# A change to a kernel

A Trainium2 kernel in raw Bass. Each change is traced through the code before it is run; then its result is given, and at the end why.

## The inputs

The reference program's inputs, by name, type and shape:

~~~text
x: float32 [4, 512, 512]
ctx_512: float32 [4, 512, 128]
mask_SxS2_bk1: bool [512, 512]
mask_BxS2_bf0: bool [4, 512]
L0_xattn_Wq: float32 [128, 128]
L0_xattn_bq: float32 [128]
L0_xattn_Wk: float32 [128, 128]
L0_xattn_bk: float32 [128]
L0_ffn_router_w: float32 [512, 8]
L0_ffn_gate_up_w: float32 [8, 512, 512]
L0_ffn_down_w: float32 [8, 256, 512]
L0_ffn_shared_gate_w: float32 [512, 256]
L0_ffn_shared_up_w: float32 [512, 256]
L0_ffn_shared_down_w: float32 [256, 512]
~~~

## The kernel

This version passes the check below. Parts that the changes do not touch are left out, as marked.

~~~python
import numpy as np
import concourse.bass as bass
from concourse import mybir
from contextlib import ExitStack
P = 128
B, S, D, H = 4, 512, 512, 128
T = B * S
TILES = T // P
RT = S // P
# ... lines 10 to 16 stand in the diff
SCALING = float(H) ** -0.5
BIG = 3e38
MASKED = -1e30
# ... lines 20 to 27 stand in the diff
    out_t = out.rearrange("(t p) d -> t p d", p=P)
    xn_dram = nc.dram_tensor("xn_rows", (T, D), f32, kind="Internal").ap()
    xn_t = xn_dram.rearrange("(t p) d -> t p d", p=P)
    stack = ExitStack()
    with stack:
        def sb(name, shape, dt=f32):
            return stack.enter_context(nc.sbuf_tensor(name, shape, dt))
        def sem(name):
# ... lines 36 to 67 stand in the diff
        mv2 = sb("mv2", [P, SLOTS, 2])
        ve1 = sb("ve1", [P, SLOTS])
        ve2 = sb("ve2", [P, SLOTS])
        rstd1 = sb("rstd1", [P, SLOTS])
        rstd2 = sb("rstd2", [P, SLOTS])
# ... lines 73 to 87 stand in the diff
        jscatter = sb("jscatter", [P, ROUTED], i32)
        gidx = sb("gidx", [P, SLOTS, 1], i32)
# ... lines 90 to 92 left out
        def old(name_, shape):
            n = int(np.prod(shape[1:]))
            at, spare[0] = spare[0], spare[0] + n
            letters = "abc"[:len(shape) - 1]
# ... lines 97 to 130 stand in the diff
        hole = sb("hole", [P, ROUTED])
        jf = sb("jf", [P, ROUTED])
        bank = [stack.enter_context(nc.psum_tensor(f"bank{i}", [P, 512], f32)) for i in range(8)]
        ps_score = bank[0:2]
        ps_xnT = bank[2:4]
        ps_logit = bank[4]
# ... lines 137 to 152 stand in the diff
        wT_ps, wT_ready, ctxT_ps, ctxT_ready, proj_ps, proj_ready = (
            sem("wT_ps"), sem("wT_ready"), sem("ctxT_ps"), sem("ctxT_ready"), sem("proj_ps"), sem("proj_ready"))
        bq_ready = sem("bq_ready")
        q_ready, score_ps, xstat, bn1_s, bn2_s, ve1_s, ve2_s = (
            sem("q_ready"), sem("score_ps"), sem("xstat"), sem("bn1_s"), sem("bn2_s"), sem("ve1_s"), sem("ve2_s"))
        rstd1_s, rstd2_s, pen_s, raw_s, max_s, nbias_s, exp_s, rinv_s, x2_s, mv2_s, xn_s = (
# ... lines 159 to 167 stand in the diff
        consts_s, prob_s, G_s, R_s, OB_s = sem("consts_s"), sem("prob_s"), sem("G_s"), sem("R_s"), sem("OB_s")
        rsum_s, rsraw_s = sem("rsum_s"), sem("rsraw_s")
        gidx_s, sidx_s = sem("gidx_s"), sem("sidx_s")
        pool_step, dve_step = sem("pool_step"), sem("dve_step")
        first_table = sem("first_table")
        block = stack.enter_context(nc.Block())
        def shift(q, r, by):
            return q + (r + by) // SLOTS, (r + by) % SLOTS
        def before(engine, value):
            if not isinstance(value, int):
                value = engine.snap(engine.to_reg(value))
                engine.wait_ge(c_pool, 1)
            return value
        def num(q, r):
            return SLOTS * q + r
# ... lines 183 to 201 stand in the diff
                sp.dma_start(out_t[t], x2[:, r, :]).then_inc(st_x2[r], 16)
                if not last:
# ... lines 204 to 214 stand in the diff
                    sp.wait_ge(st_x2[r], 16 * B)
                else:
                    sp.wait_ge(y_s, n - SLOTS + 1)
                    sp.wait_ge(jxT_ps, n - SLOTS + 1)
                sp.wait_ge(st_xn[r], 16 * B)
                sp.dma_start(xg[:, r, :], xn_t[n]).then_inc(ld_xg[r], 16)
                sp.dma_start(x2[:, r, :], out_t[n]).then_inc(ld_x2[r], 16)
            def shared_store(q, r):
                n = num(q, r)
                sp.wait_ge(y_s, n + 1)
# ... lines 225 to 236 stand in the diff
            def then(ins):
                steps[0] += 1
# ... lines 239 to 244 left out
            g.memset(ones[:], 1.0)
            g.memset(mhalf[:], -0.5).then_inc(c_pool, 1)
# ... lines 247 to 256 stand in the diff
            pool.wait_ge(pen_ready0, 2)
            def penalty(q, r):
                if not (isinstance(q, int) and q == 0):
                    pool.wait_ge(max_s, before(pool, num(q, r) - SLOTS + 1))
                g.tensor_tensor(pen[:, r, :], mask_pen[:, r, :], kpad_pen[:, q, :], ALU.add).then_inc(pen_s, 1)
            def inv_std(q, r, stat_s, mv, ve, ve_s, rstd, rstd_s):
                t = num(q, r)
                pool.wait_ge(stat_s, before(pool, t + 1))
# ... lines 265 to 270 stand in the diff
                    inv_std(nq, nr, xstat, mv1, ve1, ve1_s, rstd1, rstd1_s)
                    penalty(nq, nr)
# ... lines 273 to 280 stand in the diff
            with pool.Fori(1, B - 1) as b:
                for r in range(RT):
# ... lines 283 to 292 left out
            iota(idx8, [[0, TILES], [-1, E]], E, 0).then_inc(first_table, 1)
# ... lines 294 to 296 left out
            iota(iota1[:], [[1, P]], 1, 0)
            iota(pidx[:], [[0, 1]], T + 1, 1)
            then(g.memset(triangle[:], 1.0))
            g.affine_select(out=triangle[:], in_=triangle[:], compare_op=ALU.is_gt, fill=0.0, base=0,
                            pattern=[[1, P]], channel_multiplier=-1).then_inc(consts_s, 1)
            pool.wait_ge(G_s, 1)
            pool.wait_ge(prob_s, 1)
            then(g.tensor_tensor(R[:, :, 0], G[:, :, 0:ROUTED], G[:, :, 1:NG], ALU.subtract))
            then(g.tensor_tensor(R[:, :, 1], R[:, :, 0],
                                 prob[:].rearrange("p k t -> p (k t)").unsqueeze(2).to_broadcast([P, K * TILES, ROUTED]),
                                 ALU.mult))
            g.tensor_tensor(R[:, :, 0], R[:, :, 0],
                            tok1[:].rearrange("p k t -> p (k t)").unsqueeze(2).to_broadcast([P, K * TILES, ROUTED]),
                            ALU.mult).then_inc(R_s, 1)
            pool.wait_ge(table_s, 1)
            def gather(q, r):
                n = num(q, r)
                pool.wait_ge(jxT_ps, before(pool, n - SLOTS + 1))
                g.tensor_copy(gidx[:, r, :], jgather[:, bass.ds(n - TILES, 1)]).then_inc(gidx_s, 1)
                pool.wait_ge(gidx_s, before(pool, n - TILES + 1))
                g.indirect_dma_start(
                    out=xg[:, r, :], out_offset=None, in_=xn_dram,
                    in_offset=bass.IndirectOffsetOnAxis(ap=gidx[:, r, :], axis=0),
                    bounds_check=T - 1).then_inc(gt_xg[r], 16)
            def scatter(q, r, after_scatter=True):
                n = num(q, r)
                g.tensor_copy(sidx[:, r, :], jscatter[:, bass.ds(n - TILES, 1)]).then_inc(sidx_s, 1)
                pool.wait_ge(sidx_s, before(pool, n - TILES + 1))
                pool.wait_ge(y_s, before(pool, n + 1))
                if after_scatter:
                    pq, pr = shift(q, r, -1)
                    pool.wait_ge(add_y[pr], before(pool, 16 * (pq - J0 + 1)))
                g.indirect_dma_start(
                    out=out, out_offset=bass.IndirectOffsetOnAxis(ap=sidx[:, r, :], axis=0),
                    in_=y[:, r, :], in_offset=None, bounds_check=T + P - 1, compute_op=ALU.add).then_inc(add_y[r], 16)
            for r in range(SLOTS):
                gather(J0, r)
            for r in range(SLOTS):
                pool.wait_ge(st_y[r], 16 * J0)
# ... lines 336 to 350 left out
            for r in range(SLOTS):
                pool.wait_ge(add_y[r], 16 * (QL + (1 if r < ROUTED % SLOTS else 0)))
        @block.scalar
        def _(act):
            a = nc.scalar
            act.dma_start(mask_in[:], mask.rearrange("(r p) s -> p r s", p=P)).then_inc(ld_mask, 16)
            act.dma_start(kpad_in[:].rearrange("p b s -> p (b s)"),
                          kpad.rearrange("b s -> (b s)").partition_broadcast(P)).then_inc(ld_mask, 16)
            act.wait_ge(ld_small, 64)
            a.mul(bqk[:, 0:1], bqk[:, 0:1], SCALING).then_inc(bq_ready, 1)
            act.wait_ge(wT_ps, 1)
            a.copy(wqkT[:].rearrange("p w o -> p (w o)"), ps_proj[0][:, 0:2 * H]).then_inc(wT_ready, 1)
            act.wait_ge(bq_ready, 1)
            for b in range(B):
                act.wait_ge(ctxT_ps, b + 1)
                a.copy(ctxT[:, b % 2, :], ps_ctxT[:]).then_inc(ctxT_ready, 1)
# ... lines 367 to 370 left out
            def q_copy(q, r):
# ... lines 372 to 374 left out
                a.copy(q_tile[:, r, :], qT[:, bass.ds(P * t, P)]).then_inc(q_ready, 1)
            def expo(q, r):
                t = num(q, r)
                act.wait_ge(nbias_s, t + 1)
                a.activation(sc[:, r, :], sc[:, r, :], ACT.Exp, bias=nbias[:, r:r + 1], scale=rstd1[:, r:r + 1],
                             accum_out=rowsum[:, r:r + 1]).then_inc(exp_s, 1)
            def xnT_copy(q, r):
# ... lines 382 to 387 stand in the diff
                if not early(tq):
# ... lines 389 to 398 stand in the diff
                for d in range(RT):
                    step(*shift(b, LAG, d))
            for t in range(TILES - LAG, TILES):
                step(t // RT, t % RT, drop_q=True)
            xnT_copy(B - 1, RT - 2)
# ... lines 404 to 490 stand in the diff
                if not (isinstance(q, int) and q == 0):
                    dve.wait_ge(st_xn[r], 16 * q)
                    dve.wait_ge(xnT_ps, t - SLOTS + 1)
# ... lines 494 to 509 stand in the diff
                for d in range(RT):
# ... lines 511 to 518 stand in the diff
                steps[0] += 1
                ins.then_inc(dve_step, 1)
# ... lines 521 to 523 left out
            def choose():
                dve.wait_ge(first_table, 1)
                dve.wait_ge(lg_s, 1)
                src = lg[:]
                for k in range(K):
# ... lines 529 to 533 left out
                    if k == 0:
                        then(v.scalar_tensor_tensor(lg2, oh[:, 0], -BIG, lg[:], ALU.mult, ALU.add))
                        src = lg2
                v.tensor_scalar(top[:], top[:], -88.0, BIG, ALU.max, ALU.min).then_inc(top_s, 1)
                v.tensor_tensor(ohs[:], oh[:, 0], oh[:, 1], ALU.add).then_inc(oh_s, 1)
            def count():
# ... lines 540 to 543 left out
                v.reciprocal(prob[:], prob[:]).then_inc(prob_s, 1)
# ... lines 545 to 566 left out
            def job_of_choice():
                then(v.tensor_tensor(G, wide(slots, [P, K * TILES, NG]),
                                     a128[:].unsqueeze(1).to_broadcast([P, K * TILES, NG]), ALU.is_ge))
                v.tensor_reduce(acol[:], G[:, :, 1:NG], X, ALU.add).then_inc(G_s, 1)
                dve.wait_ge(G_s, 1)
                then(v.scalar_tensor_tensor(bcol[:], acol[:], -float(P), slots, ALU.mult, ALU.add))
            def row_of_choice(half):
                c0, c1 = half * TILES, (half + 1) * TILES
                v.tensor_tensor(OB[:, c0:c1], iota1[:].unsqueeze(1).to_broadcast([P, TILES, P]),
                                wide(bcol[:, c0:c1], [P, TILES, P]), ALU.is_equal).then_inc(OB_s, 1)
            def job_experts():
                then(v.tensor_scalar(ntile[:, 0], ntile[:, 3], float(P), 1.0, ALU.mult, ALU.add))
# ... lines 579 to 585 stand in the diff
                v.tensor_scalar(jgather[:], amap[:, 0], -1.0, 0.0, ALU.add, ALU.max)
# ... lines 587 to 605 stand in the diff
                if isinstance(q, int) and 0 < q <= J0:
                    dve.wait_ge(st_y[r], 16 * q)
                elif not isinstance(q, int) or q > J0:
                    dve.wait_ge(add_y[r], 16 * (q - J0))
                if shared:
                    dve.wait_ge(ld_x2[r], 16 * (q + 1))
# ... lines 612 to 624 stand in the diff
            count()
            job_step(0, 3, shared=True)
# ... lines 627 to 630 left out
            row_of_choice(0)
            job_step(1, 2, shared=True)
# ... lines 633 to 657 stand in the diff
            tn = nc.tensor
            pe.wait_ge(c_pool, 1)
            pe.wait_ge(ld_small, 64)
            for w in range(2):
                last = tn.transpose(ps_proj[0][:, w * H:(w + 1) * H], wqk[:, w, :], ident[:])
            last.then_inc(wT_ps, 1)
            pe.wait_ge(ld_ctx, 16)
            for b in range(B):
                if b:
                    pe.wait_ge(ctxT_ready, b)
                for r in range(RT):
                    last = tn.transpose(ps_ctxT[:, r * P:(r + 1) * P], ctx_in[:, b * RT + r, :], ident[:])
                last.then_inc(ctxT_ps, 1)
# ... lines 671 to 673 left out
                for w in range(2):
                    if b:
                        pe.wait_ge(proj_ready, 2 * b - 1 + w)
                    tn.matmul(ps_proj[w][:], wqkT[:, w, :], ctxT[:, b % 2, :], start=True, stop=True).then_inc(proj_ps, 1)
            pe.wait_ge(proj_ready, 2 * B)
            pe.wait_ge(ld_rw, 16)
            def scores(q, r):
                t = num(q, r)
                pe.wait_ge(q_ready, t + 1)
                if not (isinstance(q, int) and num(q, r) < 2):
                    pe.wait_ge(raw_s, t - 1)
                tn.matmul(ps_score[r % 2][:], q_tile[:, r, :], kT[:, bass.ds(S * q, S)], start=True,
                          stop=True).then_inc(score_ps, 1)
            def xn_transpose(q, r):
# ... lines 688 to 691 left out
                for k in range(KC):
                    last = tn.transpose(ps_xnT[r % 2][:, k * P:(k + 1) * P], xn[:, r, k * P:(k + 1) * P], ident[:])
                last.then_inc(xnT_ps, 1)
            def logits(q, r):
                t = num(q, r)
                pe.wait_ge(xnT_ready, t + 1)
                for k in range(KC):
                    last = tn.matmul(ps_logit[:, bass.ds(E * t, E)], xT[:, r % 2, k, :], rw[:, k, :],
                                     start=(k == 0), stop=(k == KC - 1))
                last.then_inc(logit_ps, 1)
            def step(q, r, last=False):
                if not last:
                    scores(*shift(q, r, 1))
                pq, pr = shift(q, r, -2)
# ... lines 706 to 719 left out
            def x_transpose(q, r):
                n = num(q, r)
                if isinstance(q, int) and q < J0:
# ... lines 723 to 760 stand in the diff
                if not early(pq):
                    h_transpose(pq, pr)
                gate_up(q, r)
                if not last:
                    x_transpose(*shift(q, r, 1))
                if not early(pq):
                    down(pq, pr)
# ... lines 768 to 774 stand in the diff
            pe.wait_ge(oh_s, 1)
            tn.matmul(ps_rank[:, 0:TILES * E], triangle[:], ohs[:].rearrange("p t e -> p (t e)"), start=True, stop=True)
# ... lines 777 to 782 left out
            for i in range(K * TILES):
                last = tn.matmul(ps_map[:, 0:2 * ROUTED], OB[:, i, :], R[:, i].rearrange("p a j -> p (a j)"),
                                 start=(i == 0), stop=(i == K * TILES - 1))
            last.then_inc(map_ps, 1)
# ... lines 787 to 794 stand in the diff
                    job_step(q, r)
            for r in range(JOBS % SLOTS):
# ... lines 797 to 800 left out
        'L0_xattn_bk', 'L0_ffn_router_w', 'L0_ffn_gate_up_w', 'L0_ffn_down_w', 'L0_ffn_shared_gate_w',
        'L0_ffn_shared_up_w', 'L0_ffn_shared_down_w']
# ... lines 803 to 809 stand in the diff
        arrays[f"in_{name}"] = a
        args.append(nc.dram_tensor(f"in_{name}", a.shape, mybir.dt.from_np(a.dtype), kind="ExternalInput").ap())
# ... lines 812 to 815 left out
~~~

## The check

Each version is built for the chip and then run in the instruction-level simulator with its race detector on. The run must end, and the outputs must be finite and agree with the reference within bounds. A version can fail by a data race, a semaphore race, a deadlock, NaN or inf, wrong values, a read of memory that it has not written, or a refusal by the build. The simulator fills memory that was never written with NaN and refuses most reads of bytes that still belong to an earlier tile. The race detector takes semaphore waits and drains, with what follows from them, as order. Queue order serves between TensorE's matmuls and transposes, except in the row-tile case below; on another engine it does not order a compute instruction's write after an earlier compute instruction's read, whatever the distance. It also counts as data races, when nothing orders them, two engines on one PSUM bank and 32-partition quadrant, reads included; two matmuls from different row tiles of one tiling mode into one bank and quadrant; and two Pool instructions in which different Q7 cores both read or both write the same 16 partitions, the cores being counted from each operand's start partition. A wait on an engine's compute instruction covers its earlier compute instructions. Most reads of SBUF or PSUM bytes last written under another tensor's name are refused, padding included.

## Change 1, to the kernel above

~~~diff
--- before.py
+++ after.py
@@ -10,7 +10,9 @@
 KC = D // P
 E, K, I = 8, 2, 256
 IC = I // P
-SHARED = E
+SHARED = 0
+LATE = E // 2 + 2
+CH = 2
 ROUTED = (K * T + E * (P - 1)) // P
 JOBS = TILES + ROUTED
 EPS = 1e-5
@@ -20,8 +22,10 @@
 LAG = 2
 HEAD = RT + LAG
 LOOP_END = B - 1
+SCRATCH = 2048
 SLOTS = 4
 def build(nc, x, ctx, mask, kpad, wq, bq, wk, bk, router_w, gate_up_w, down_w, sg_w, su_w, sd_w, out):
+    f32r = mybir.dt.float32r
     f32, bf16, i32, u8 = mybir.dt.float32, mybir.dt.bfloat16, mybir.dt.int32, mybir.dt.uint8
     ALU, ACT, X = mybir.AluOpType, mybir.ActivationFunctionType, mybir.AxisListType.X
     x_t = x.rearrange("b (r p) d -> (b r) p d", p=P)
@@ -36,32 +40,53 @@
             return stack.enter_context(nc.semaphore(name))
         def sems(name, n=SLOTS):
             return [sem(f"{name}{i}") for i in range(n)]
-        gu = sb("gu", [P, E + 1, KC, 2 * I])
-        dn = sb("dn", [P, E + 1, IC, D])
+        LN = E + 1 - LATE
+        under = ExitStack()
+        def u(name, shape, dt=f32):
+            return under.enter_context(nc.sbuf_tensor(name, shape, dt))
+        u("gu_hi_head", [P, LATE, KC, 2 * I])
+        qkT = u("qkT", [P, 2 * T])
+        ctx_in = u("ctx_in", [P, TILES, H])
+        u("dn_hi_head", [P, LATE, IC, D])
+        ctxT = u("ctxT", [P, 2, S])
+        mask_in = u("mask_in", [P, RT, S], u8)
+        kpad_in = u("kpad_in", [P, B, S], u8)
+        q_tile = u("q_tile", [P, SLOTS, P])
+        u("dn_hi_rest", [P, LN * IC * D - 2 * S - (RT + B) * S // 4 - SLOTS * P])
+        u("gu_lo_head", [P, LATE, KC, 2 * I], bf16)
+        pens = u("pens", [P, RT + B + SLOTS, S], bf16)
+        u("dn_lo_head", [P, LATE, IC, D], bf16)
+        wqk = u("wqk", [P, 2, H])
+        wqkT = u("wqkT", [P, 2, H])
+        oh = u("oh", [P, K, TILES, E])
+        ohs = u("ohs", [P, TILES, E])
+        triangle = u("triangle", [P, P])
+        iota1 = u("iota1", [P, P])
+        u("dn_lo_rest", [P, LN * IC * D - 4 * H - 2 * K * TILES * E - 2 * TILES * E - 4 * P], bf16)
+        xT = u("xT", [P, 2, KC, P])
+        xn = u("xn", [P, SLOTS, D])
+        under.close()
+        gu_hi = sb("gu_hi", [P, E + 1, KC, 2 * I], f32r)
+        dn_hi = sb("dn_hi", [P, E + 1, IC, D], f32r)
+        gu_lo = sb("gu_lo", [P, E + 1, KC, 2 * I], bf16)
+        dn_lo = sb("dn_lo", [P, E + 1, IC, D], bf16)
+        x_hi = sb("x_hi", [P, 2, KC, P], f32r)
+        x_lo = sb("x_lo", [P, 2, KC, P], f32r)
+        h_lo = sb("h_lo", [P, 2, IC, P], f32r)
+        x_bf = sb("x_bf", [P, 2, KC, P], bf16)
+        mask_pen = pens[:, 0:RT]
+        kpad_pen = pens[:, RT:RT + B]
+        pen = pens[:, RT + B:]
+        qT = qkT[:, 0:T]
+        kT = qkT[:, T:2 * T]
+        stage = sb("stage", [P, 3, CH, D])
         rw = sb("rw", [P, KC, E])
-        wqk = sb("wqk", [P, 2, H])
-        wqkT = sb("wqkT", [P, 2, H])
         bqk = sb("bqk", [P, 2])
         ident = sb("ident", [P, P])
         ones = sb("ones", [P, P])
-        triangle = sb("triangle", [P, P])
-        ctx_all = sb("ctx_all", [P, TILES * H + 2 * S])
-        ctx_in = ctx_all[:, 0:TILES * H].rearrange("p (t h) -> p t h", h=H)
-        ctxT = ctx_all[:, TILES * H:].rearrange("p (a s) -> p a s", a=2)
-        qkT = sb("qkT", [P, 2 * T])
-        qT = qkT[:, 0:T]
-        kT = qkT[:, T:2 * T]
-        q_tile = sb("q_tile", [P, SLOTS, P])
-        mask_in = sb("mask_in", [P, RT, S], u8)
-        kpad_in = sb("kpad_in", [P, B, S], u8)
-        pens = sb("pens", [P, RT + B + SLOTS, S], bf16)
-        mask_pen = pens[:, 0:RT]
-        kpad_pen = pens[:, RT:RT + B]
-        pen = pens[:, RT + B:]
         xin = sb("xin", [P, SLOTS, D])
         sc = sb("sc", [P, SLOTS, S])
         x2 = sb("x2", [P, SLOTS, D])
-        xn = sb("xn", [P, SLOTS, D])
         bn1 = sb("bn1", [P, SLOTS, 6])
         mv1 = sb("mv1", [P, SLOTS, 2])
         bn2 = sb("bn2", [P, SLOTS, 6])
@@ -73,15 +98,13 @@
         rowmax = sb("rowmax", [P, SLOTS])
         nbias = sb("nbias", [P, SLOTS])
         rowsum = sb("rowsum", [P, SLOTS])
-        rsraw = sb("rsraw", [P, SLOTS])
         rinv = sb("rinv", [P, SLOTS])
         mhalf = sb("mhalf", [P, 1])
         xg = sc
-        xT = sb("xT", [P, 2, KC, P])
-        sg = sb("sg", [P, 2, I])
+        y = xin
         h = sb("h", [P, 2, I])
-        hT = sb("hT", [P, 2, IC, P])
-        y = xin
+        h_hi = sb("h_hi", [P, 2, IC, P], f32r)
+        h_bf = sb("h_bf", [P, 2, IC, P], bf16)
         jprob = sb("jprob", [P, JOBS])
         jexpert = sb("jexpert", [P, JOBS], i32)
         jgather = sb("jgather", [P, ROUTED], i32)
@@ -97,34 +120,32 @@
             return pens[:].rearrange("p r s -> p (r s)").bitcast(f32)[:, at:at + n].rearrange(
                 f"p ({' '.join(letters)}) -> p {' '.join(letters)}", **dict(zip(letters[1:], shape[2:])))
         G = old("G", [P, K * TILES, NG])
-        lg = sb("lg", [P, TILES, E])
         eq = old("eq", [P, TILES, E])
         key = old("key", [P, TILES, E])
         lg2 = old("lg2", [P, TILES, E])
-        oh = sb("oh", [P, K, TILES, E])
-        ohs = sb("ohs", [P, TILES, E])
+        idx8 = old("idx8", [P, TILES, E])
+        rank = old("rank", [P, 2, TILES, E])
+        cum = old("cum", [P, 2, TILES, E])
+        k128 = old("k128", [P, E, TILES])
+        cmp = old("cmp", [P, E, TILES])
+        place = old("place", [P, TILES, E])
+        ecmp = old("ecmp", [P, ROUTED, E])
+        lg = sb("lg", [P, TILES, E])
         top = sb("top", [P, K, TILES])
         best = sb("best", [P, TILES])
         prob = sb("prob", [P, K, TILES])
         pexp = sb("pexp", [P, K, TILES])
-        idx8 = old("idx8", [P, TILES, E])
-        rank = old("rank", [P, 2, TILES, E])
-        cum = old("cum", [P, 2, TILES, E])
         cnt = sb("cnt", [P, E])
-        k128 = old("k128", [P, E, TILES])
-        cmp = old("cmp", [P, E, TILES])
         ntile = sb("ntile", [P, 4, E])
-        place = old("place", [P, TILES, E])
         slot1 = sb("slot1", [P, K, TILES])
         base = sb("base", [P, E])
         a128 = sb("a128", [P, NG])
-        R = ctx_all[:, 0:K * TILES * 2 * ROUTED].rearrange("p (c m a) -> p c m a", m=2, a=ROUTED)
         acol = sb("acol", [P, K * TILES])
         bcol = sb("bcol", [P, K * TILES])
         tok1 = sb("tok1", [P, K, TILES])
-        iota1 = sb("iota1", [P, P])
         OB = qkT[:].rearrange("p (c j) -> p c j", j=P)
-        ecmp = sb("ecmp", [P, ROUTED, E])
+        R = stage[:].rearrange("p s c d -> p (s c d)")[:, 0:K * TILES * 2 * ROUTED].rearrange(
+            "p (c m a) -> p c m a", m=2, a=ROUTED)
         efl = sb("efl", [P, ROUTED])
         amap = sb("amap", [P, 2, ROUTED])
         pidx = sb("pidx", [P, 1])
@@ -137,16 +158,18 @@
         ps_ctxT = bank[7]
         ps_proj = bank[5:7]
         ps_g = bank[0:2]
-        ps_xT = bank[2]
+        ps_xT = [bank[2], bank[7]]
         ps_hT = bank[3]
         ps_y = bank[5:7]
         ps_rank = bank[4]
-        ps_map = bank[7]
-        ld_ctx, ld_small, ld_mask, ld_rw, ld_ws, ld_w = sem("ld_ctx"), sem("ld_small"), sem("ld_mask"), sem("ld_rw"), sem("ld_ws"), sem("ld_w")
+        ps_map = bank[4]
+        ld_ctx, ld_small, ld_mask, ld_rw = sem("ld_ctx"), sem("ld_small"), sem("ld_mask"), sem("ld_rw")
         ld_x, st_x2, st_xn = sems("ld_x"), sems("st_x2"), sems("st_xn")
         ld_xg, ld_x2, st_y = sems("ld_xg"), sems("ld_x2"), sems("st_y")
         gt_xg, add_y = sems("gt_xg"), sems("add_y")
         st_trash = sem("st_trash")
+        ld_st = sems("ld_st", 3)
+        hi_s, lo_s = sem("hi_s"), sem("lo_s")
         c_pool = sem("c_pool")
         c_zero = sem("c_zero")
         pen_ready0 = sem("pen_ready0")
@@ -159,9 +182,9 @@
             sem("rstd1_s"), sem("rstd2_s"), sem("pen_s"), sem("raw_s"), sem("max_s"), sem("nbias_s"), sem("exp_s"),
             sem("rinv_s"), sem("x2_s"), sem("mv2_s"), sem("xn_s"))
         xnT_ps, xnT_ready, logit_ps = sem("xnT_ps"), sem("xnT_ready"), sem("logit_ps")
-        jxT_ps, jxT_s, g_ps, silu_s, h_s, hT_ps, hT_s, y_ps, y_s = (
-            sem("jxT_ps"), sem("jxT_s"), sem("g_ps"), sem("silu_s"), sem("h_s"), sem("hT_ps"), sem("hT_s"),
-            sem("y_ps"), sem("y_s"))
+        jxT_ps, xhi_s, xbf_s, xlo_s, g_ps, silu_s, h_s, hT_ps, hhi_s, hbf_s, hlo_s, y_ps, y_s = (
+            sem("jxT_ps"), sem("xhi_s"), sem("xbf_s"), sem("xlo_s"), sem("g_ps"), sem("silu_s"), sem("h_s"),
+            sem("hT_ps"), sem("hhi_s"), sem("hbf_s"), sem("hlo_s"), sem("y_ps"), sem("y_s"))
         lg_s, top_s, pexp_s, oh_s, rank_ps, rank_s, map_ps, map_s, table_s = (
             sem("lg_s"), sem("top_s"), sem("pexp_s"), sem("oh_s"), sem("rank_ps"), sem("rank_s"),
             sem("map_ps"), sem("map_s"), sem("table_s"))
@@ -183,19 +206,35 @@
         J0 = TILES // SLOTS
         def early(q):
             return isinstance(q, int) and q < 0
+        def third(pair, place, i):
+            return pair[0][:, place, CH * i:CH * (i + 1), :] if i < 2 else pair[1][:, place]
+        gu_src = gate_up_w.rearrange("e (k p) f -> e p k f", p=P)
+        dn_src = down_w.rearrange("e (k p) d -> e p k d", p=P)
+        def chunk_number(expert, i):
+            return 3 * (expert + 1) + i
         @block.sync
         def _(sp):
             sp.dma_start(wqk[:, 0, :], wq).then_inc(ld_small, 16)
             sp.dma_start(wqk[:, 1, :], wk).then_inc(ld_small, 16)
             sp.dma_start(bqk[:, 0:1], bq.rearrange("(p o) -> p o", o=1)).then_inc(ld_small, 16)
             sp.dma_start(bqk[:, 1:2], bk.rearrange("(p o) -> p o", o=1)).then_inc(ld_small, 16)
-            sp.dma_start(ctx_in, ctx.rearrange("b (r p) h -> p (b r) h", p=P)).then_inc(ld_ctx, 16)
+            sp.dma_start(ctx_in[:], ctx.rearrange("b (r p) h -> p (b r) h", p=P)).then_inc(ld_ctx, 16)
             for r in range(SLOTS):
                 sp.dma_start(xin[:, r, :], x_t[r]).then_inc(ld_x[r], 16)
             sp.dma_start(rw[:], router_w.rearrange("(k p) e -> p k e", p=P)).then_inc(ld_rw, 16)
-            sp.dma_start(gu[:, SHARED, :, 0:I], sg_w.rearrange("(k p) f -> p k f", p=P)).then_inc(ld_ws, 16)
-            sp.dma_start(gu[:, SHARED, :, I:2 * I], su_w.rearrange("(k p) f -> p k f", p=P)).then_inc(ld_ws, 16)
-            sp.dma_start(dn[:, SHARED], sd_w.rearrange("(k p) d -> p k d", p=P)).then_inc(ld_ws, 16)
+            for i in range(2):
+                for half, w in enumerate((sg_w, su_w)):
+                    sp.dma_start(stage[:, i, :, half * I:(half + 1) * I],
+                                 w.rearrange("(k p) f -> p k f", p=P)[:, CH * i:CH * (i + 1), :]).then_inc(ld_st[i], 16)
+            sp.dma_start(stage[:, 2, 0, :], sd_w.rearrange("(k p) d -> p k d", p=P)[:, 0, :]).then_inc(ld_st[2], 16)
+            sp.dma_start(stage[:, 2, 1, :], sd_w.rearrange("(k p) d -> p k d", p=P)[:, 1, :]).then_inc(ld_st[2], 16)
+            def weights(expert, i):
+                c = chunk_number(expert, i)
+                sp.wait_ge(hi_s, c - 2)
+                sp.wait_ge(lo_s, c - 2)
+                src = gu_src[expert, :, CH * i:CH * (i + 1), :] if i < 2 else dn_src[expert]
+                for a in range(CH):
+                    sp.dma_start(stage[:, i, a, :], src[:, a, :]).then_inc(ld_st[i], 16)
             def attention_io(q, r, last=False):
                 t = num(q, r)
                 sp.wait_ge(x2_s, t + 1)
@@ -204,11 +243,17 @@
                     sp.dma_start(xin[:, r, :], x_t[t + SLOTS]).then_inc(ld_x[r], 16)
                 sp.wait_ge(xn_s, t + 1)
                 sp.dma_start(xn_t[t], xn[:, r, :]).then_inc(st_xn[r], 16)
+            for i in range(3):
+                weights(0, i)
             with sp.Fori(0, B - 1) as b:
                 for r in range(RT):
                     attention_io(b, r)
+                    if r < 3:
+                        weights(b + 1, r)
             for r in range(RT):
                 attention_io(B - 1, r, last=True)
+                if r < 3:
+                    weights(B, r)
             def shared_load(q, r):
                 n = num(q, r)
                 if isinstance(q, int) and q == 0:
@@ -225,12 +270,16 @@
                 sp.dma_start(out_t[n], y[:, r, :]).then_inc(st_y[r], 16)
             for r in range(SLOTS):
                 shared_load(0, r)
-            with sp.Fori(0, TILES // SLOTS - 1) as q:
+            for q in range(J0 - 1):
                 for r in range(SLOTS):
                     shared_store(q, r)
                     shared_load(q + 1, r)
-            for r in range(SLOTS):
-                shared_store(TILES // SLOTS - 1, r)
+            sp.wait_ge(map_ps, 1)
+            for e in range(B + 1, E):
+                for i in range(3):
+                    weights(e, i)
+                shared_store(J0 - 1, e - B - 1)
+            shared_store(J0 - 1, SLOTS - 1)
         @block.gpsimd
         def _(pool):
             steps = [0]
@@ -247,10 +296,6 @@
             zeros = xT[:].rearrange("p s k t -> p (s k t)")[:, 0:D]
             then(g.memset(zeros, 0.0))
             g.dma_start(out_t[TILES], zeros).then_inc(st_trash, 16)
-            for e in range(E):
-                act_w = gate_up_w[e].rearrange("(k p) f -> p k f", p=P)
-                g.dma_start(gu[:, e], act_w).then_inc(ld_w, 16)
-                g.dma_start(dn[:, e], down_w[e].rearrange("(k p) d -> p k d", p=P)).then_inc(ld_w, 16)
             pool.wait_ge(ld_mask, 32)
             g.tensor_scalar(mask_pen, mask_in[:], MASKED, None, ALU.mult).then_inc(pen_ready0, 1)
             g.tensor_scalar(kpad_pen, kpad_in[:], MASKED, None, ALU.mult).then_inc(pen_ready0, 1)
@@ -265,6 +310,10 @@
                 g.tensor_scalar(ve[:, r:r + 1], mv[:, r, 1:2], EPS, None, ALU.add).then_inc(ve_s, 1)
                 pool.wait_ge(ve_s, before(pool, t + 1))
                 g.tensor_tensor(rstd[:, r:r + 1], ve[:, r:r + 1], mhalf[:], ALU.pow).then_inc(rstd_s, 1)
+            def low_part(place, i, c):
+                pool.wait_ge(hi_s, before(pool, c + 1))
+                g.tensor_tensor(third((gu_lo, dn_lo), place, i), stage[:, i],
+                                third((gu_hi, dn_hi), place, i).bitcast(f32), ALU.subtract).then_inc(lo_s, 1)
             def step(q, r, first=False, last=False):
                 if not last:
                     nq, nr = shift(q, r, 1)
@@ -273,8 +322,12 @@
                 if not first:
                     pq, pr = shift(q, r, -1)
                     inv_std(pq, pr, mv2_s, mv2, ve2, ve2_s, rstd2, rstd2_s)
+                if r < 3:
+                    low_part(q + 1, r, chunk_number(q, r))
             inv_std(0, 0, xstat, mv1, ve1, ve1_s, rstd1, rstd1_s)
             penalty(0, 0)
+            for i in range(3):
+                low_part(SHARED, i, i)
             step(0, 0, first=True)
             for r in range(1, RT):
                 step(0, r)
@@ -382,6 +435,9 @@
                 t = num(q, r)
                 act.wait_ge(xnT_ps, t + 1)
                 a.copy(xT[:, r % 2].rearrange("p k t -> p (k t)"), ps_xnT[r % 2][:]).then_inc(xnT_ready, 1)
+            def high_part(place, i, c, visit):
+                act.wait_ge(ld_st[i], 32 * (visit + 1))
+                a.copy(third((gu_hi, dn_hi), place, i), stage[:, i]).then_inc(hi_s, 1)
             def step(q, r, drop_q=False):
                 expo(q, r)
                 tq, tr = shift(q, r, -2)
@@ -389,10 +445,14 @@
                     xnT_copy(tq, tr)
                 if not drop_q:
                     q_copy(*shift(q, r, 2))
+                if r < 3:
+                    high_part(q + 1, r, chunk_number(q, r), q + 1)
             act.wait_ge(proj_ready, 2 * B)
             act.wait_ge(st_trash, 16)
             q_copy(0, 0)
             q_copy(0, 1)
+            for i in range(3):
+                high_part(SHARED, i, i, 0)
             for t in range(HEAD):
                 step(t // RT, t % RT)
             with act.Fori(1, LOOP_END) as b:
@@ -404,87 +464,108 @@
             xnT_copy(B - 1, RT - 1)
             act.wait_ge(logit_ps, TILES)
             a.copy(lg[:].rearrange("p t e -> p (t e)"), ps_logit[:, 0:TILES * E]).then_inc(lg_s, 1)
-            def jxT_copy(q, r):
+            def x_high(q, r):
                 n = num(q, r)
                 act.wait_ge(jxT_ps, n + 1)
-                a.copy(xT[:, r % 2].rearrange("p k t -> p (k t)"), ps_xT[:]).then_inc(jxT_s, 1)
+                if not (isinstance(q, int) and n < 2):
+                    act.wait_ge(g_ps, n - 1)
+                bank_ = ps_xT[r % 2][:].rearrange("p (k t) -> p k t", k=KC)
+                a.copy(x_hi[:, r % 2], bank_).then_inc(xhi_s, 1)
+                a.copy(x_bf[:, r % 2], bank_).then_inc(xbf_s, 1)
+            def h_high(q, r):
+                n = num(q, r)
+                act.wait_ge(hT_ps, n + 1)
+                if not (isinstance(q, int) and n < 2):
+                    act.wait_ge(y_ps, n - 1)
+                bank_ = ps_hT[:, 0:I].rearrange("p (c t) -> p c t", c=IC)
+                a.copy(h_hi[:, r % 2], bank_).then_inc(hhi_s, 1)
+                a.copy(h_bf[:, r % 2], bank_).then_inc(hbf_s, 1)
             def silu(q, r):
                 n = num(q, r)
                 act.wait_ge(g_ps, n + 1)
-                a.activation(sg[:, r % 2, :], ps_g[r % 2][:, 0:I], ACT.Silu,
+                if not (isinstance(q, int) and n < 2):
+                    act.wait_ge(hT_ps, n - 1)
+                a.activation(h[:, r % 2, :], ps_g[r % 2][:, 0:I], ACT.Silu,
                              scale=jprob[:, bass.ds(n, 1)]).then_inc(silu_s, 1)
             def job_step(q, r, last=False):
+                pq, pr = shift(q, r, -1)
+                if not early(pq):
+                    h_high(pq, pr)
                 silu(q, r)
                 if not last:
-                    jxT_copy(*shift(q, r, 1))
+                    x_high(*shift(q, r, 1))
             act.wait_ge(first_table, 1)
-            jxT_copy(0, 0)
+            for r in range(SLOTS):
+                act.wait_ge(st_xn[r], 16 * B)
+            act.wait_ge(logit_ps, TILES)
+            x_high(0, 0)
             act.wait_ge(top_s, 1)
             a.activation(pexp[:], top[:], ACT.Exp, scale=-1.0).then_inc(pexp_s, 1)
-            job_step(0, 0)
-            job_step(0, 1)
+            for n in range(2):
+                job_step(0, n)
             act.wait_ge(rank_ps, 1)
             a.copy(rank.rearrange("p a t e -> p (a t e)"), ps_rank[:, 0:2 * TILES * E]).then_inc(rank_s, 1)
-            job_step(0, 2)
-            job_step(0, 3)
-            for r in range(SLOTS):
-                job_step(1, r)
-            job_step(2, 0)
-            job_step(2, 1)
+            for n in range(2, 10):
+                job_step(n // SLOTS, n % SLOTS)
             act.wait_ge(map_ps, 1)
             a.copy(amap[:].rearrange("p a j -> p (a j)"), ps_map[:, 0:2 * ROUTED]).then_inc(map_s, 1)
-            job_step(2, 2)
-            job_step(2, 3)
-            for r in range(SLOTS):
-                job_step(3, r)
-            act.wait_ge(table_s, 1)
+            for n in range(10, TILES):
+                if n == TILES - 1:
+                    act.wait_ge(table_s, 1)
+                job_step(n // SLOTS, n % SLOTS)
+                for c in (2 * (n - 10), 2 * (n - 10) + 1):
+                    e, i = B + c // 3, c % 3
+                    high_part(e + 1, i, chunk_number(e, i), e + 1)
             QF = JOBS // SLOTS
-            with act.Fori(TILES // SLOTS, QF) as q:
+            with act.Fori(J0, QF) as q:
                 for r in range(SLOTS):
                     job_step(q, r)
             for r in range(JOBS % SLOTS):
                 job_step(QF, r, last=(r == JOBS % SLOTS - 1))
+            h_high(QF, JOBS % SLOTS - 1)
         @block.vector
         def _(dve):
             v = nc.vector
-            def stats(q, r, src, arrived, arrived_at, bn, bn_s, mv, mv_s):
-                t = num(q, r)
-                dve.wait_ge(arrived, arrived_at)
-                v.bn_stats(bn[:, r, :], src[:, r, :]).then_inc(bn_s, 1)
-                dve.wait_ge(bn_s, before(dve, t + 1))
+            def x_stats(q, r):
+                dve.wait_ge(ld_x[r], 16 * (q + 1))
+                v.bn_stats(bn1[:, r, :], xin[:, r, :]).then_inc(bn1_s, 1)
+            def x2_stats(q, r):
+                dve.wait_ge(x2_s, num(q, r) + 1)
+                v.bn_stats(bn2[:, r, :], x2[:, r, :]).then_inc(bn2_s, 1)
+            def aggregate(q, r, bn, bn_s, mv, mv_s):
+                dve.wait_ge(bn_s, before(dve, num(q, r) + 1))
                 v.bn_aggr(mv[:, r, :], bn[:, r, :]).then_inc(mv_s, 1)
-            def x_stats(q, r):
-                stats(q, r, xin, ld_x[r], 16 * (q + 1), bn1, bn1_s, mv1, xstat)
-            def scores(q, r):
+            def raw_scores(q, r):
                 t = num(q, r)
                 dve.wait_ge(score_ps, t + 1)
                 dve.wait_ge(xstat, t + 1)
                 v.scalar_tensor_tensor(sc[:, r, :], xin[:, r, :], mv1[:, r, 0:1], ps_score[r % 2][:],
                                        ALU.subtract, ALU.mult).then_inc(raw_s, 1)
+            def mask_and_max(q, r):
+                t = num(q, r)
                 dve.wait_ge(raw_s, before(dve, t + 1))
                 dve.wait_ge(pen_s, before(dve, t + 1))
                 v.tensor_tensor_reduce(out=sc[:, r, :], in0=sc[:, r, :], in1=pen[:, r, :], scale=1.0, scalar=-BIG,
                                        op0=ALU.add, op1=ALU.max, accum_out=rowmax[:, r:r + 1]).then_inc(max_s, 1)
+            def neg_max(q, r):
+                t = num(q, r)
                 dve.wait_ge(max_s, t + 1)
                 dve.wait_ge(rstd1_s, t + 1)
                 v.scalar_tensor_tensor(nbias[:, r:r + 1], rowmax[:, r:r + 1], -1.0, rstd1[:, r:r + 1],
                                        ALU.mult, ALU.mult).then_inc(nbias_s, 1)
-            def residual(q, r):
-                t = num(q, r)
-                dve.wait_ge(exp_s, t + 1)
+            def kept_sum(q, r):
+                dve.wait_ge(exp_s, num(q, r) + 1)
                 v.scalar_tensor_tensor(rowsum[:, r:r + 1], rowmax[:, r:r + 1], MASKED / 2, rowsum[:, r:r + 1],
                                        ALU.is_gt, ALU.mult).then_inc(rsum_s, 1)
-                dve.wait_ge(rsum_s, t + 1)
-                v.reciprocal(rsraw[:, r:r + 1], rowsum[:, r:r + 1]).then_inc(rsraw_s, 1)
-                dve.wait_ge(rsraw_s, t + 1)
-                v.scalar_tensor_tensor(rinv[:, r:r + 1], rowmax[:, r:r + 1], MASKED / 2, rsraw[:, r:r + 1],
-                                       ALU.is_gt, ALU.mult).then_inc(rinv_s, 1)
-                dve.wait_ge(rinv_s, t + 1)
+            def inv_sum(q, r):
+                dve.wait_ge(rsum_s, num(q, r) + 1)
+                v.reciprocal(rinv[:, r:r + 1], rowsum[:, r:r + 1]).then_inc(rinv_s, 1)
+            def residual(q, r):
+                dve.wait_ge(rinv_s, num(q, r) + 1)
                 if not (isinstance(q, int) and q == 0):
                     dve.wait_ge(st_x2[r], 16 * q)
                 v.scalar_tensor_tensor(x2[:, r, :], sc[:, r, :], rinv[:, r:r + 1], xin[:, r, :],
                                        ALU.mult, ALU.add).then_inc(x2_s, 1)
-                stats(q, r, x2, x2_s, t + 1, bn2, bn2_s, mv2, mv2_s)
             def normal(q, r):
                 t = num(q, r)
                 dve.wait_ge(rstd2_s, t + 1)
@@ -494,16 +575,29 @@
                 v.tensor_scalar(xn[:, r, :], x2[:, r, :], mv2[:, r, 0:1], rstd2[:, r:r + 1],
                                 ALU.subtract, ALU.mult).then_inc(xn_s, 1)
             def step(q, r, last=False):
+                one, two = shift(q, r, -1), shift(q, r, -2)
+                lag1, lag2 = not early(one[0]), not early(two[0])
+                raw_scores(q, r)
+                if lag1:
+                    kept_sum(*one)
+                mask_and_max(q, r)
+                if lag1:
+                    inv_sum(*one)
+                neg_max(q, r)
+                if lag1:
+                    residual(*one)
                 if not last:
                     x_stats(*shift(q, r, 1))
-                scores(q, r)
-                pq, pr = shift(q, r, -1)
-                if not early(pq):
-                    residual(pq, pr)
-                pq, pr = shift(q, r, -2)
-                if not early(pq):
-                    normal(pq, pr)
+                if lag1:
+                    x2_stats(*one)
+                if not last:
+                    aggregate(*shift(q, r, 1), bn1, bn1_s, mv1, xstat)
+                if lag2:
+                    normal(*two)
+                if lag1:
+                    aggregate(*one, bn2, bn2_s, mv2, mv2_s)
             x_stats(0, 0)
+            aggregate(0, 0, bn1, bn1_s, mv1, xstat)
             for t in range(HEAD):
                 step(t // RT, t % RT)
             with dve.Fori(1, LOOP_END) as b:
@@ -511,8 +605,12 @@
                     step(*shift(b, LAG, d))
             for t in range(TILES - LAG, TILES):
                 step(t // RT, t % RT, last=(t == TILES - 1))
+            kept_sum(B - 1, RT - 1)
+            inv_sum(B - 1, RT - 1)
             residual(B - 1, RT - 1)
             normal(B - 1, RT - 2)
+            x2_stats(B - 1, RT - 1)
+            aggregate(B - 1, RT - 1, bn2, bn2_s, mv2, mv2_s)
             normal(B - 1, RT - 1)
             steps = [0]
             def then(ins):
@@ -579,7 +677,7 @@
                 then(v.tensor_tensor(ecmp[:], wide(a128[:, 0:ROUTED], [P, ROUTED, E]),
                                      ntile[:, 0].unsqueeze(1).to_broadcast([P, ROUTED, E]), ALU.is_ge))
                 then(v.tensor_reduce(efl[:], ecmp[:], X, ALU.add))
-                v.tensor_scalar(jexpert[:, TILES:JOBS], efl[:], float(E - 1), None, ALU.min)
+                v.tensor_scalar(jexpert[:, TILES:JOBS], efl[:], float(E - 1), 1.0, ALU.min, ALU.add)
             def tables():
                 dve.wait_ge(map_s, 1)
                 then(v.tensor_scalar(hole[:], amap[:, 0], 0.0, None, ALU.is_equal))
@@ -587,19 +685,31 @@
                 then(v.scalar_tensor_tensor(jf[:], hole[:], pidx[:], amap[:, 0], ALU.mult, ALU.add))
                 v.tensor_copy(jprob[:, TILES:JOBS], amap[:, 1])
                 v.tensor_scalar(jscatter[:], jf[:], -1.0, None, ALU.add).then_inc(table_s, 1)
-            def hT_copy(q, r):
-                n = num(q, r)
-                dve.wait_ge(hT_ps, n + 1)
-                if n is not None and not (isinstance(q, int) and num(q, r) < 2):
+            def h_low(q, r):
+                n = num(q, r)
+                dve.wait_ge(hhi_s, n + 1)
+                if not (isinstance(q, int) and n < 2):
                     dve.wait_ge(y_ps, n - 1)
-                v.tensor_copy(hT[:, r % 2].rearrange("p c t -> p (c t)"), ps_hT[:, 0:I]).then_inc(hT_s, 1)
+                v.tensor_tensor(h_lo[:, r % 2], ps_hT[:, 0:I].rearrange("p (c t) -> p c t", c=IC),
+                                h_hi[:, r % 2].bitcast(f32), ALU.subtract).then_inc(hlo_s, 1)
+            def x_low(q, r):
+                n = num(q, r)
+                dve.wait_ge(xbf_s, n + 1)
+                if not (isinstance(q, int) and n < 2):
+                    dve.wait_ge(g_ps, n - 1)
+                v.tensor_tensor(x_lo[:, r % 2], ps_xT[r % 2][:].rearrange("p (k t) -> p k t", k=KC),
+                                x_hi[:, r % 2].bitcast(f32), ALU.subtract).then_inc(xlo_s, 1)
+            def low_part(expert, i):
+                dve.wait_ge(hi_s, chunk_number(expert, i) + 1)
+                v.tensor_tensor(third((gu_lo, dn_lo), expert + 1, i), stage[:, i],
+                                third((gu_hi, dn_hi), expert + 1, i).bitcast(f32), ALU.subtract).then_inc(lo_s, 1)
             def gated(q, r):
                 n = num(q, r)
+                if isinstance(q, int) and n == TILES:
+                    dve.wait_ge(table_s, 1)
                 dve.wait_ge(silu_s, n + 1)
-                if not (isinstance(q, int) and num(q, r) < 2):
-                    dve.wait_ge(hT_ps, n - 1)
                 v.scalar_tensor_tensor(h[:, r % 2, :], ps_g[r % 2][:, I:2 * I], jprob[:, bass.ds(n, 1)],
-                                       sg[:, r % 2, :], ALU.mult, ALU.mult).then_inc(h_s, 1)
+                                       h[:, r % 2, :], ALU.mult, ALU.mult).then_inc(h_s, 1)
             def y_out(q, r, shared):
                 n = num(q, r)
                 dve.wait_ge(y_ps, n + 1)
@@ -612,13 +722,18 @@
                     v.tensor_tensor(y[:, r, :], ps_y[r % 2][:], x2[:, r, :], ALU.add).then_inc(y_s, 1)
                 else:
                     v.tensor_copy(y[:, r, :], ps_y[r % 2][:]).then_inc(y_s, 1)
-            def job_step(q, r, shared=False):
+            def job_step(q, r, shared=False, last=False):
                 pq, pr = shift(q, r, -1)
                 if not early(pq):
-                    hT_copy(pq, pr)
+                    h_low(pq, pr)
                 gated(q, r)
+                if not last:
+                    x_low(*shift(q, r, 1))
                 if not early(pq):
                     y_out(pq, pr, shared)
+            for r in range(SLOTS):
+                dve.wait_ge(st_xn[r], 16 * B)
+            x_low(0, 0)
             choose()
             for r in range(3):
                 job_step(0, r, shared=True)
@@ -633,25 +748,24 @@
             row_of_choice(1)
             job_step(1, 3, shared=True)
             job_experts()
-            job_step(2, 0, shared=True)
-            job_step(2, 1, shared=True)
-            job_step(2, 2, shared=True)
+            for n in range(8, 11):
+                job_step(n // SLOTS, n % SLOTS, shared=True)
             tables()
-            job_step(2, 3, shared=True)
-            for r in range(SLOTS):
-                job_step(3, r, shared=True)
+            for n in range(11, TILES + 1):
+                c0 = 2 * (n - 11)
+                for c in (c0, c0 + 1):
+                    low_part(B + c // 3, c % 3)
+                job_step(n // SLOTS, n % SLOTS, shared=True)
             QF = JOBS // SLOTS
-            dve.wait_ge(table_s, 1)
-            job_step(TILES // SLOTS, 0, shared=True)
             for r in range(1, SLOTS):
-                job_step(TILES // SLOTS, r)
-            with dve.Fori(TILES // SLOTS + 1, QF) as q:
+                job_step(J0, r)
+            with dve.Fori(J0 + 1, QF) as q:
                 for r in range(SLOTS):
                     job_step(q, r)
             for r in range(JOBS % SLOTS):
-                job_step(QF, r)
+                job_step(QF, r, last=(r == JOBS % SLOTS - 1))
             lq, lr = QF, JOBS % SLOTS - 1
-            hT_copy(lq, lr)
+            h_low(lq, lr)
             y_out(lq, lr, False)
         @block.tensor
         def _(pe):
@@ -723,38 +837,53 @@
                     pe.wait_ge(ld_xg[r], 16 * (q + 1))
                 else:
                     pe.wait_ge(gt_xg[r], 16 * (q - J0 + 1))
-                if not (isinstance(q, int) and num(q, r) == 0):
-                    pe.wait_ge(jxT_s, n)
+                if not (isinstance(q, int) and num(q, r) < 2):
+                    pe.wait_ge(xlo_s, n - 1)
                 for k in range(KC):
-                    last = tn.transpose(ps_xT[:, k * P:(k + 1) * P], xg[:, r, k * P:(k + 1) * P], ident[:])
+                    last = tn.transpose(ps_xT[r % 2][:, k * P:(k + 1) * P], xg[:, r, k * P:(k + 1) * P], ident[:])
                 last.then_inc(jxT_ps, 1)
             def expert(n):
                 return pe.value_load(jexpert[0:1, bass.ds(n, 1)], min_val=0, max_val=E)
             def gate_up(q, r):
                 n = num(q, r)
                 e = expert(n)
-                pe.wait_ge(jxT_s, n + 1)
+                pe.wait_ge(xhi_s, n + 1)
                 if not (isinstance(q, int) and num(q, r) < 2):
                     pe.wait_ge(h_s, n - 1)
                 for k in range(KC):
-                    last = tn.matmul(ps_g[r % 2][:], xT[:, r % 2, k, :], gu[:, e, k, :], start=(k == 0), stop=(k == KC - 1))
+                    tn.matmul(ps_g[r % 2][:], x_hi[:, r % 2, k, :], gu_hi[:, e, k, :], start=(k == 0), stop=False)
+                pe.wait_ge(xbf_s, n + 1)
+                for k in range(KC):
+                    tn.matmul(ps_g[r % 2][:], x_bf[:, r % 2, k, :], gu_lo[:, e, k, :], start=False, stop=False)
+                pe.wait_ge(xlo_s, n + 1)
+                for k in range(KC):
+                    last = tn.matmul(ps_g[r % 2][:], x_lo[:, r % 2, k, :], gu_hi[:, e, k, :], start=False,
+                                     stop=(k == KC - 1))
                 last.then_inc(g_ps, 1)
             def h_transpose(q, r):
                 n = num(q, r)
                 pe.wait_ge(h_s, n + 1)
                 if not (isinstance(q, int) and num(q, r) == 0):
-                    pe.wait_ge(hT_s, n)
+                    pe.wait_ge(hlo_s, n)
+                    pe.wait_ge(hbf_s, n)
                 for c in range(IC):
                     last = tn.transpose(ps_hT[:, c * P:(c + 1) * P], h[:, r % 2, c * P:(c + 1) * P], ident[:])
                 last.then_inc(hT_ps, 1)
             def down(q, r):
                 n = num(q, r)
                 e = expert(n)
-                pe.wait_ge(hT_s, n + 1)
+                pe.wait_ge(hhi_s, n + 1)
                 if not (isinstance(q, int) and num(q, r) < 2):
                     pe.wait_ge(y_s, n - 1)
                 for c in range(IC):
-                    last = tn.matmul(ps_y[r % 2][:], hT[:, r % 2, c, :], dn[:, e, c, :], start=(c == 0), stop=(c == IC - 1))
+                    tn.matmul(ps_y[r % 2][:], h_hi[:, r % 2, c, :], dn_hi[:, e, c, :], start=(c == 0), stop=False)
+                pe.wait_ge(hbf_s, n + 1)
+                for c in range(IC):
+                    tn.matmul(ps_y[r % 2][:], h_bf[:, r % 2, c, :], dn_lo[:, e, c, :], start=False, stop=False)
+                pe.wait_ge(hlo_s, n + 1)
+                for c in range(IC):
+                    last = tn.matmul(ps_y[r % 2][:], h_lo[:, r % 2, c, :], dn_hi[:, e, c, :], start=False,
+                                     stop=(c == IC - 1))
                 last.then_inc(y_ps, 1)
             def job_step(q, r, last=False):
                 pq, pr = shift(q, r, -1)
@@ -768,7 +897,7 @@
             pe.wait_ge(first_table, 1)
             pe.wait_ge(raw_s, TILES)
             x_transpose(0, 0)
-            pe.wait_ge(ld_ws, 16 * 3)
+            pe.wait_ge(lo_s, 3)
             job_step(0, 0)
             job_step(0, 1)
             pe.wait_ge(consts_s, 1)
@@ -787,8 +916,8 @@
             for n in range(10, TILES):
                 if n == TILES - 1:
                     pe.wait_ge(table_s, 1)
-                    pe.wait_ge(ld_w, 16 * 2 * E)
                 job_step(n // SLOTS, n % SLOTS)
+            pe.wait_ge(lo_s, 3 * (E + 1))
             QF = JOBS // SLOTS
             with pe.Fori(TILES // SLOTS, QF) as q:
                 for r in range(SLOTS):
@@ -803,7 +932,7 @@
 def kernel(**inputs):
     import concourse.bacc as _bacc
     from concourse.bass_utils import run_bass_kernel_spmd as _run
-    nc = _bacc.Bacc("TRN2", target_bir_lowering=False, num_devices=1)
+    nc = _bacc.Bacc("TRN2", target_bir_lowering=False, num_devices=1, dynamic_dma_scratch_size=SCRATCH)
     arrays, args = {}, []
     for name in _INS:
         a = np.ascontiguousarray(inputs[name])
~~~

### Trace

1. Hunks in diff order.
- Constants: `SHARED = 0`, `LATE = 6`, `CH = 2`, `SCRATCH = 2048`, f32r.
- SBUF: the `under` stack is closed, then `gu_hi`, `dn_hi`, `gu_lo`, `dn_lo`, `x_hi`, `x_lo`, `h_lo`, `x_bf` and `stage` take its addresses; `rsraw` and `sg` go; `h_hi`, `h_bf` come.
- Views: `old` gains `ecmp`; `R` moves onto `stage`.
- PSUM: `ps_xT` becomes banks 2 and 7; `ps_map` bank 4.
- Semaphores: `ld_st`, `hi_s`, `lo_s`, split x/h semaphores.
- sync: staged `weights`. gpsimd: `low_part`; its weight DMAs go. scalar: `high_part`, `x_high`, `h_high`. vector: reordered attention, `h_low`, `x_low`, `low_part`.
- tensor: three products per matmul group, new waits.
- Bacc: scratch size.

2. Layout of `under`, bytes per partition. `gu_hi_head` 6*2048*4 = 49152, `qkT` 16384, `ctx_in` 8192: 73728, equal to `gu_hi` (9*2048*4). `dn_hi_head` 24576, `ctxT` 4096, `mask_in` 2048, `kpad_in` 2048, `q_tile` 2048, `dn_hi_rest` (3072-1024-1024-512 = 512 floats) 2048: 36864, equal to `dn_hi`. `gu_lo_head` 24576 plus `pens` 12288 = 36864, equal to `gu_lo`.

3. The `dn_lo` part. `dn_lo` is 9*1024*2 = 18432. Under it: head 12288, `wqk` 1024, `wqkT` 1024, `oh` 1024, `ohs` 512, `triangle` 512, `iota1` 512: 16896. The filler should be 1536 bytes, or 768 bf16. The line gives `LN * IC * D - 4 * H - 2 * K * TILES * E - 2 * TILES * E - 4 * P` = 3072-512-512-256-512 = 1280 bf16 = 2560 bytes. The two weight tensors hold 512 floats, which are 1024 bf16, while the line subtracts 512. So `xT` starts 1024 bytes past `x_hi`.

4. Where do `xT` and `xn` end? The four weight tensors end at 165888. `xT` lies at 166912..171008 and `xn` at 171008..179200. In the new stack `x_hi` is 165888..169984, `x_lo` ends at 174080, `h_lo` at 176128, `x_bf` at 178176, and `stage` begins there. Slot 3 of `xn` is 177152..179200, so its last 1024 bytes coincide with `stage[:, 0, 0, 0:256]`. All sizes are multiples of 32, so padding does not shift this.

5. Are those two users ordered? `stage[:, 0]` carries chunk 0 of each expert that is staged during attention. `normal(0, 3)` runs in vector step t=5 and waits `rstd2_s` >= 4 only. Pool's step t=4 runs `inv_std(0, 3, mv2...)`, which increments `rstd2_s` to 4, and only then `low_part(2, 0, 6)`, which reads `stage[:, 0]`. The vector's other Pool waits at t=5, `pen_s` >= 6 and `rstd1_s` >= 6, come from instructions ahead of that `low_part` too. Nothing makes the vector wait for `lo_s` >= 7, which that `low_part` raises, before this write. The write to `xn[:, 3]` and the Pool read of `stage[:, 0]` are unordered.

6. The scalar side: `high_part(2, 0, 6, 2)` follows `expo` in act step t=4. The vector's `kept_sum` at t=5 waits `exp_s` >= 5, fired before that copy. So this read is unordered against `xn[:, 3]` as well. The DMA `weights(2, 0)` follows the store of `xn[:, 3]` on the sync queue but waits only `x2_s`, `xn_s`, `hi_s` and `lo_s`, not `st_xn[3]`; the Trainium skill's DMA page says two DMAs on one queue are not ordered. A third unordered pair.

7. `R` on `stage`: 32*2*39 = 2496 of 3072 floats, hence all three slots. The sync engine loads `weights(B, r)`, expert 4, during the last four tiles; scalar converts it only at n=10, c=0..2, after `map_ps`. Pool writes `R` after `G_s` and `prob_s`, before the map. The printed lines give Pool no wait on `ld_st` for that visit, and expert 4's staged values would be lost even in order. Some Pool lines there (294 to 296) are left out.

8. Total space: weights and x/h low parts 178176, `stage` 12288, `rw`, `bqk`, `ident`, `ones` 1184, `xin`, `sc`, `x2` 24576, `h`, `h_hi`, `h_bf` 5120: 221344. Small tensors: statistics 544, job tables 832, router 1824, map 832. Sum 225376 against 229376-2048 = 227328, assuming the scratch argument counts bytes per partition. It fits as far as printed. `old`: 1280+384+128+256+256+128+128+128+312 = 3000 of 3072 floats, inside `pens`.

9. Deadlock check on staging: `weights(0, 0)` has c=3, waits 1 on both counters, met by the shared chunk. `weights(5, 0)` has c=18, waits 16; fifteen chunks come from attention and the sixteenth from n=10 (scalar) and n=11 (vector), neither of which needs expert 5. `ld_st` for expert 4 is 32*6 = 192, matching six visits. No cycle.

10. Accumulation: each group has `start` on its first product alone and a bank to itself; f32r pairs with f32r and bf16 with bf16. `ps_xT[1]` in bank 7 is last used by `ps_ctxT` much earlier. `h` is written in place by `gated` after `silu_s`, and `silu` waits `hT_ps` >= n-1; these close. `x_high` waits all `st_xn` and `logit_ps`, covering old readers of `xT` and `xn`.

11. Ranking. The 1024-byte overrun makes `xn` slot 3 share bytes with `stage[:, 0]`, with several pairs that no wait orders on any schedule; it arises at the fifth attention tile, before `R`. Refused reads under a foreign name or wrong values could follow from the same bytes, but depend on timing. The forecast is a data race.

Verdict before the run: it fails with a data race (chance of passing: 4 in 100).

### Result

The version read memory that it had not written, or went out of bounds.

~~~text
RuntimeError: Attempt to read data for sbuf tensor stage (id: 35) accessed memory that's potentially conflicting with
  - xn (line 46, 
~~~

## Trying a fix

Steps 3 and 4 found it: `dn_lo_rest` subtracts `4 * H` where `wqk` and `wqkT` need `8 * H`. The `xn` that the message names, allocated at line 46 by `u`, therefore shares 1024 bytes with `stage`. The message is cut there, so the reading engine is not shown.

~~~diff
--- before.py
+++ after.py
@@ -63,5 +63,5 @@
         triangle = u("triangle", [P, P])
         iota1 = u("iota1", [P, P])
-        u("dn_lo_rest", [P, LN * IC * D - 4 * H - 2 * K * TILES * E - 2 * TILES * E - 4 * P], bf16)
+        u("dn_lo_rest", [P, LN * IC * D - 8 * H - 2 * K * TILES * E - 2 * TILES * E - 4 * P], bf16)
         xT = u("xT", [P, 2, KC, P])
         xn = u("xn", [P, SLOTS, D])
@@ -253,6 +253,4 @@
             for r in range(RT):
                 attention_io(B - 1, r, last=True)
-                if r < 3:
-                    weights(B, r)
             def shared_load(q, r):
                 n = num(q, r)
@@ -271,14 +269,13 @@
             for r in range(SLOTS):
                 shared_load(0, r)
-            for q in range(J0 - 1):
-                for r in range(SLOTS):
-                    shared_store(q, r)
-                    shared_load(q + 1, r)
-            sp.wait_ge(map_ps, 1)
-            for e in range(B + 1, E):
-                for i in range(3):
-                    weights(e, i)
-                shared_store(J0 - 1, e - B - 1)
-            shared_store(J0 - 1, SLOTS - 1)
+            for n in range(TILES):
+                shared_store(n // SLOTS, n % SLOTS)
+                if n < TILES - SLOTS:
+                    shared_load(n // SLOTS + 1, n % SLOTS)
+                if n == 9:
+                    sp.wait_ge(map_ps, 1)
+                if 9 <= n < TILES - 1:
+                    for c in (2 * (n - 9), 2 * (n - 9) + 1):
+                        weights(B + c // 3, c % 3)
         @block.gpsimd
         def _(pool):
@@ -688,5 +685,5 @@
             def h_low(q, r):
                 n = num(q, r)
-                dve.wait_ge(hhi_s, n + 1)
+                dve.wait_ge(hbf_s, n + 1)
                 if not (isinstance(q, int) and n < 2):
                     dve.wait_ge(y_ps, n - 1)
~~~

`xn` now ends at 178176, where `stage` begins. Three hidden faults are mended too: step 7's `R` over expert 4; chunk 18, needed by scalar at n=11, whose load waited `y_s` >= 12, which needs scalar's n=12; and `h_low` reading `ps_hT` beside the `h_bf` copy. Each pair of chunks now loads after a store that waits at most `y_s` >= n, so no cycle appears. Left-out lines remain the risk. Chance of passing: 68 in 100.

The patched version passed the check.

The run confirms that the patched version as a whole passes in the simulator; it was not run on a chip. No hunk was run alone: by the sizes the `8 * H` line cures the fault, and the other hunks address faults that no message had shown. In the forecast's "`y_s` >= n", `n` is scalar's job number; in the patch's sync loop the store numbered `n` waits `y_s` >= `n + 1`. The patch gives up loading expert 4 during attention: that load now waits for `map_ps`.

## Why change 1 failed

The check's rule on bytes last written under another tensor's name decides; the sizes are in the code. The reader is likely `high_part` or `low_part`. Before the change `xn` had its own allocation and `stage` did not exist, so no two names met there.

A chip would have the same shared addresses and no wait that orders the reads of `stage[:, 0]` by scalar and Pool in step t=4 against the vector's write of `xn[:, 3]`, so weights could be corrupted there too (not run).

The trace in hindsight. Steps 3 to 6 found the cause; steps 9 and 11 are false, and step 10 left a gap. Step 11 set refused reads aside because they "depend on timing", yet the races it preferred come from the same bytes, and the check lists such a read as a failure. Whether the detector would have reported a race in a completed run is not known.

Step 6 claims too much for its third pair. Within one ring a later packet's write comes after an earlier packet's read, so the load is unordered against the store's read only where their packets for the shared bytes run on different engines. The other pairs of steps 5 and 6 do not rest on this.

Step 10 closed PSUM without visiting `h_low`. It waited `hhi_s`, then read `ps_hT`, while scalar's second copy, into `h_bf`, reads the same bank 3. Nothing ordered the two; the Trainium skill's PSUM page counts two reading engines as a collision. The patched version waits `hbf_s`.

Step 9's "No cycle" is false. The sync engine issued `weights(5, 0)` only after `shared_store(2, 3)`, which waits `y_s` >= 12. The twelfth `y_s` comes from `y_out(2, 3)` in the vector's job 12, behind `low_part(5, 0)`, which waits for scalar's `high_part` of that same load. This is a deadlock that the run stopped too early to show. The patched version issues that load after `shared_store(2, 2)`, which waits `y_s` >= 11.

Step 7 was right that expert 4's staged values would be lost, except that scalar reaches `c=2` at n=11. All three parts are converted after `map_ps`, hence after `R` is written. The patched version loads expert 4 only after `map_ps`, when `R` has been read.

To carry over. When padding places old tensors under new ones, convert every subtracted size to the filler's dtype and compare the last old tensor's end with the start of the next live buffer. If such an overlap has two users under different names, weigh the refused read as well as the race.
